# A change to a kernel

A Trainium2 kernel in Tile. Each change is traced through the code before it is run; then its result is given, and at the end why.

## The inputs

From the reference program:

~~~python
kernel_name = 'mk_conv_seq_d4_conv_nchw512_2cd87b'
~~~

The reference program's inputs, by name, type and shape:

~~~text
x: float32 [4, 512, 32, 32]
L0_conv_Wp: float32 [1536, 512]
L0_conv_bp: float32 [1536]
L0_conv_Wo: float32 [512, 512]
L0_conv_bo: float32 [512]
L1_conv_wq: float32 [64, 512]
L1_conv_bq: float32 [64]
L1_conv_wk: float32 [64, 512]
L1_conv_bk: float32 [64]
L1_conv_wv: float32 [512, 512]
L1_conv_bv: float32 [512]
L1_conv_gamma: float32 [1]
L2_conv_norm_w: float32 [512]
L2_conv_w_qkv: float32 [1536, 512]
L2_conv_b_qkv: float32 [1536]
L2_conv_w_proj: float32 [512, 512]
L2_conv_b_proj: float32 [512]
L3_conv_norm_w: float32 [512]
L3_conv_norm_b: float32 [512]
L3_conv_qkv_w: float32 [1536, 512]
L3_conv_qkv_b: float32 [1536]
L3_conv_proj_w: float32 [512, 512]
L3_conv_proj_b: float32 [512]
~~~

## The kernel

This version passes the check below. Parts that the changes do not touch are left out, as marked.

~~~python
import itertools
from contextlib import ExitStack
import numpy as np
import concourse.bacc as bacc
import concourse.bass as bass
import concourse.tile as tile
from concourse import mybir
from concourse._compat import with_exitstack
from concourse.bass_utils import run_bass_kernel_spmd
from concourse.masks import make_identity
F32 = mybir.dt.float32
AF = mybir.ActivationFunctionType
ALU = mybir.AluOpType
AX = mybir.AxisListType
P = 128
B = 4
C = 512
S = 1024
NC = C // P
NT = S // P
TB = 512
NTB = S // TB
QT = TB // P
M = 64
# ... lines 25 to 37 left out
COL = {}
for _name, _n in COLS:
    COL[_name] = sum(n for _, n in COLS[: len(COL)])
NCOLS = sum(n for _, n in COLS)
@with_exitstack
def general_path(ctx: ExitStack, tc: tile.TileContext, d: dict, out: bass.AP):
    nc = tc.nc
    const = ctx.enter_context(tc.tile_pool(name="const", bufs=1))
    xpool = ctx.enter_context(tc.tile_pool(name="xpool", bufs=1))
    wpool = ctx.enter_context(tc.tile_pool(name="wpool", bufs=1))
    work = ctx.enter_context(tc.tile_pool(name="work", bufs=1))
    small = ctx.enter_context(tc.tile_pool(name="small", bufs=4))
# ... lines 50 to 53 left out
    def acc_tile():
        return ps_acc.tile([P, TB], F32, tag="acc", name="acc")
    def load_wqkv(src, split=False):
        t = wpool.tile([P, NC, 3 * C], F32, tag="wqkv", name="wqkv")
# ... lines 58 to 63 left out
        t = wpool.tile([P, NC, C], F32, tag="wo", name="wo")
        nc.sync.dma_start(t, src.rearrange("(c p) o -> p c o", p=P))
        return t
    xs = [xpool.tile([P, NC, S], F32, tag=f"x{b}", name=f"x{b}") for b in range(B)]
    xin = d["x"].rearrange("b (c p) s -> b p c s", p=P)
    xout = out.rearrange("b (c p) s -> b p c s", p=P)
    cols = const.tile([P, NCOLS], F32, name="cols")
    nc.sync.dma_start(cols, d["cols"])
    wqkv, wview = load_wqkv(d["wqkv0"], split=True)
# ... lines 73 to 75 left out
    wo = load_wo(d["wo0"])
    for b in range(1, B):
        nc.sync.dma_start(xs[b], xin[b])
    wqk1 = work.tile([P, NC, 2 * M], F32, tag="xn", bufs=2, name="wqk1")
    nc.sync.dma_start(wqk1, d["wqk1"].rearrange("(c p) o -> p c o", p=P))
    wv1 = work.tile([P, NC, C], F32, tag="xn", bufs=2, name="wv1")
# ... lines 82 to 104 left out
    def col(name, c, p0=0, p1=P):
        return cols[p0:p1, COL[name] + c : COL[name] + c + 1]
    def project_qkv(wqkv, bias, scale, src):
        q = work.tile([P, NC, S], F32, tag="q", name="q")
        k = work.tile([P, NC, S], F32, tag="k", name="k")
        v = work.tile([P, NT, C], F32, tag="v", name="v")
        for tb in range(NTB):
            xb = src(tb)
            for o in range(2 * NC):
                ps = acc_tile()
                for c in range(NC):
                    nc.tensor.matmul(
                        ps, lhsT=wqkv[:, c, bass.ts(o, P)], rhs=xb[:, c, :],
                        start=(c == 0), stop=(c == NC - 1),
                    )
                if o < NC:
                    nc.vector.tensor_scalar(
                        q[:, o, bass.ts(tb, TB)], ps, col(bias, o), scale, ALU.add, ALU.mult
                    )
                else:
                    nc.scalar.activation(
                        k[:, o - NC, bass.ts(tb, TB)], ps, AF.Identity, bias=col(bias, o)
                    )
            for t in range(QT):
                ps = acc_tile()
                for c in range(NC):
                    nc.tensor.matmul(
                        ps, lhsT=xb[:, c, bass.ts(t, P)], rhs=wqkv[:, c, 2 * C : 3 * C],
                        start=(c == 0), stop=(c == NC - 1),
                    )
                if t % 2:
                    nc.scalar.copy(v[:, tb * QT + t, :], ps)
                else:
                    nc.vector.tensor_copy(v[:, tb * QT + t, :], ps)
        return q, k, v
    def attention(b, q, k, v, heads, bias, wo, bo, hooks, last):
        hd = C // heads
# ... lines 142 to 150 left out
        def scores(i):
            qb, h, t = items[i]
            chunks, p0, p1 = head_rows(h)
# ... lines 154 to 171 left out
        def transposes(i):
            qb, h, t = items[i]
            if t == 0:
                pts[qb, h] = [
                    work.tile([P, NT // 2, TB], F32, tag="pt", bufs=3, name="pt") for _ in range(2)
                ]
            pr = probs.pop(i)
            for half in range(2):
# ... lines 180 to 182 left out
                dst = pts[qb, h][half][:, :, bass.ts(t, P)]
# ... lines 184 to 187 left out
        def values(qb, h):
            pt = pts.pop((qb, h))
            if h == 0:
                ots[qb] = work.tile([P, NC, TB], F32, tag="ot", name="ot")
            chunks, p0, p1 = head_rows(h)
            for c in chunks:
# ... lines 194 to 201 left out
                nc.scalar.activation(
                    ots[qb][p0:p1, c, :], ps[p0:p1, :], AF.Identity,
                    bias=col(bias, 2 * NC + c, p0, p1),
                )
        def project_out(qb):
            ot = ots.pop(qb)
            for o in range(NC):
# ... lines 209 to 214 left out
                xv = x[:, o, bass.ts(qb, TB)]
# ... lines 216 to 235 left out
    def attention_layer(wqkv, wo, bias, bo, heads, norm=None, after_qkv=None, last=False):
        scale = float(C // heads) ** -0.5
        steps = NTB * heads * QT
        ready = {}
        def normed(b, tb):
            ready[b, tb] = norm(b, tb)
# ... lines 242 to 244 left out
        for b in range(B):
            if norm is None:
                src = lambda tb: xs[b][:, :, bass.ts(tb, TB)]
            else:
                src = lambda tb: ready.pop((b, tb))
            q, k, v = project_qkv(wqkv, bias, scale, src)
            hooks = {}
# ... lines 252 to 258 left out
    wqkv = load_wqkv(d["wqkv2"])
    wo = load_wo(d["wo2"])
    bv1 = work.tile([P, C], F32, tag="pr", bufs=2, name="bv1")
    nc.sync.dma_start(bv1, d["bv1"].partition_broadcast(P))
    def softplus(z, e, u, l):
        nc.vector.scalar_tensor_tensor(e, z, -1.0, z, ALU.mult, ALU.min)
        nc.scalar.activation(e, e, AF.Exp)
        nc.vector.tensor_scalar(u, e, 1.0, None, ALU.add)
        nc.scalar.activation(l, u, AF.Ln)
        nc.vector.scalar_tensor_tensor(u, u, 1.0, e, ALU.subtract, ALU.subtract)
        nc.vector.tensor_tensor(l, l, u, ALU.subtract)
        nc.vector.scalar_tensor_tensor(z, z, 0.0, l, ALU.max, ALU.add)
    def linear_attention(b):
# ... lines 272 to 274 left out
        for tb in range(NTB):
# ... lines 276 to 285 left out
        ps = acc_tile()
# ... lines 287 to 310 left out
        kv = work.tile([M, C], F32, tag="pt", bufs=3, name="kv")
        ps = acc_tile()
# ... lines 313 to 318 left out
        ps = acc_tile()
# ... lines 320 to 324 left out
        for tb in range(NTB):
# ... lines 326 to 328 left out
            rd = work.tile([M, TB], F32, tag="pt", bufs=3, name="rd")
            nc.vector.reciprocal(rd, ps[:M, :])
            nc.vector.tensor_tensor(qv, qv, rd, ALU.mult)
            for o in range(NC):
                ps = acc_tile()
                nc.tensor.matmul(ps, lhsT=kv[:, bass.ts(o, P)], rhs=qv, start=True, stop=True)
                xv = x[:, o, bass.ts(tb, TB)]
# ... lines 336 to 340 left out
    def layer_norm(b, tb):
        x = xs[b][:, :, bass.ts(tb, TB)]
        xn = work.tile([P, NC, TB], F32, tag="xn", bufs=2, name="ln")
# ... lines 344 to 356 left out
        nc.scalar.activation(rstd, var, AF.Sqrt, bias=eps, scale=1.0 / C)
# ... lines 358 to 363 left out
    wqkv3 = []
# ... lines 365 to 369 left out
    def group_norm(b, tb):
        x = xs[b]
        if tb == 0:
# ... lines 373 to 396 left out
            nc.vector.tensor_tensor(a, a, cols[:, COL["nw3"] : COL["nw3"] + NC], ALU.mult)
            nc.vector.tensor_tensor(sh, gm, a, ALU.mult)
            nc.vector.tensor_tensor(sh, cols[:, COL["nb3"] : COL["nb3"] + NC], sh, ALU.subtract)
            affine[b] = a, sh
        a, sh = affine[b]
        xn = work.tile([P, NC, TB], F32, tag="xn", bufs=2, name="gn")
        for c in range(NC):
            nc.vector.tensor_scalar(
                xn[:, c, :], x[:, c, bass.ts(tb, TB)], a[:, c : c + 1], sh[:, c : c + 1],
                ALU.mult, ALU.add,
            )
        return xn
    wo = load_wo(d["wo3"])
    attention_layer(wqkv3[0], wo, "bqkv3", "bo3", heads=4, norm=group_norm, last=True)
@with_exitstack
def plain_path(ctx: ExitStack, tc: tile.TileContext, d: dict, out: bass.AP, count):
    nc = tc.nc
    const = ctx.enter_context(tc.tile_pool(name="const", bufs=1))
    xpool = ctx.enter_context(tc.tile_pool(name="xpool", bufs=1))
    wpool = ctx.enter_context(tc.tile_pool(name="wpool", bufs=1))
    work = ctx.enter_context(tc.tile_pool(name="work", bufs=1))
    small = ctx.enter_context(tc.tile_pool(name="small", bufs=2))
# ... lines 419 to 421 left out
    def acc_tile():
        return ps_acc.tile([P, TB], F32, tag="acc", name="acc")
    def two_tile(name):
        return ps_sc.tile([P, 2, TB], F32, tag="sc", name=name)
    def row_tile(name):
        return work.tile([P, TB], F32, tag="row", bufs=3, name=name)
    def pt_tile(name):
# ... lines 429 to 434 stand in the diff
        t = wpool.tile([P, NC, 3 * C], F32, tag="wqkv", name="wqkv")
        nc.sync.dma_start(t, src.rearrange("(c p) o -> p c o", p=P))
        return t
    def load_wo(src):
# ... lines 439 to 448 stand in the diff
    wqkv0 = wpool.tile([P, NC, 3 * C], F32, tag="wqkv", name="wqkv")
    wview = d["wqkv0"].rearrange("(c p) o -> p c o", p=P)
    for c in range(NC):
        nc.sync.dma_start(xs[0][:, c, :TB], xin[0, :, c, :TB])
# ... lines 453 to 462 stand in the diff
    wv1 = chunks_tile("xn", "wv1", 2)
    nc.sync.dma_start(wv1, d["wv1"].rearrange("(c p) o -> p c o", p=P))
    block1 = chunks_tile("xn", "block1", 2)
    wqk1 = block1[:, 0, :].rearrange("p (c o) -> p c o", c=NC)
    nc.sync.dma_start(wqk1, d["wqk1"].rearrange("(c p) o -> p c o", p=P))
    feat = block1[:, 1:3, :].rearrange("p a s -> p (a s)")
    kv = block1[:, 3, :]
    bv1 = const.tile([P, C], F32, name="bv1")
    nc.sync.dma_start(bv1, d["bv1"].partition_broadcast(P))
# ... lines 472 to 474 left out
    nc.sync.dma_start(gamma, d["gamma"].partition_broadcast(P))
# ... lines 476 to 481 left out
    UNITS = B * NTB * (NC + 1 + NC)
# ... lines 483 to 494 left out
    def col(name, c, p0=0, p1=P):
        return cols[p0:p1, COL[name] + c : COL[name] + c + 1]
    def product(ps, lhs, rhs):
        for c in range(NC):
            nc.tensor.matmul(ps, lhsT=lhs(c), rhs=rhs(c), start=(c == 0), stop=(c == NC - 1))
    later, pieces = [], []
    def tick():
        for item in later:
            item[0] -= 1
        while later and later[0][0] <= 0:
            later.pop(0)[1]()
    def slot():
        tick()
        if pieces:
            pieces.pop(0)()
    def flush():
        while later:
# ... lines 512 to 584 stand in the diff
            ]
            for i, (f, o) in enumerate(order):
# ... lines 587 to 637 stand in the diff
        pair = hd < P
        x = xs[b]
        groups = NC // nk
        nsteps = NT if pair else NT // 2
        steps = [
            (qb, g, i) for qb in range(NTB) for g in range(groups) for i in range(nsteps)
        ]
        pts, accs, rds, outs, ots = {}, {}, {}, {}, {}
        half = lambda i: slice(i * P // 2, (i + 1) * P // 2)
        def scores(n):
            qb, g, i = steps[n]
            ps = two_tile("sc")
            if pair:
                for h, s in itertools.product(range(2), range(2)):
                    nc.tensor.matmul(
                        ps[half(h), s, :], lhsT=key(g, i)[half(s), half(h)],
                        rhs=q[half(s), g, bass.ts(qb, TB)], start=True, stop=True,
# ... lines 655 to 663 left out
            pt = pt_tile("pt")
            nc.scalar.activation(pt, ps, AF.Exp, scale=scale)
            pts[n] = pt
            if i == 1:
                accs[qb, g] = acc = sum_tile("sum")
                nc.vector.tensor_tensor(acc, pts[n - 1], pt, ALU.add)
            elif i > 1:
                acc = accs[qb, g]
                nc.vector.tensor_tensor(acc, acc, pt, ALU.add)
            if i == nsteps - 1 and not pair:
                nc.vector.tensor_tensor(acc[:, 0, :], acc[:, 0, :], acc[:, 1, :], ALU.add)
        def values(n):
            qb, g, i = steps[n]
            pt = pts.pop(n)
            if i == 0:
                outs[qb, g] = [acc_tile() for _ in range(2 if pair else nk)]
            if pair:
# ... lines 681 to 687 stand in the diff
                    if g == 0:
                        ots[qb] = chunks_tile("ot", "ot")
                    lower, upper = outs.pop((qb, g))
                    o = ots[qb][:, g, :]
                    nc.scalar.copy(o, lower)
                    nc.vector.tensor_tensor(o, o, upper, ALU.add)
                return
            for s in range(2):
                j = 2 * i + s
# ... lines 697 to 703 stand in the diff
            acc = accs.pop((qb, g))
            ps = acc_tile() if groups > 1 else two_tile("rowsum")[:, 0, :]
            if pair:
                upper = acc_tile()
                for s, r in itertools.product(range(2), range(2)):
                    nc.tensor.matmul(
                        (ps, upper)[r][half(s), :], lhsT=ones[half(r), :hd],
                        rhs=acc[half(r), s, :], start=True, stop=True,
                    )
                lower, ps = ps, row_tile("rs")
                nc.scalar.copy(ps, lower)
# ... lines 715 to 717 left out
            rd = rds[qb, g] = row_tile("rd")
            nc.vector.reciprocal(rd, ps)
            n = next(unit)
            nc.vector.tensor_reduce(tops[:, 0, n : n + 1], ps, AX.X, ALU.max)
            nc.vector.tensor_reduce(tops[:, 1, n : n + 1], rd, AX.X, ALU.max)
        def normalise(qb, g):
            rd = rds.pop((qb, g))
            if wo is None:
                for m, o in enumerate(outs.pop((qb, g))):
                    t = row_tile("t")
                    nc.vector.tensor_tensor(t, o, rd, ALU.mult)
                    xv = x[:, m, bass.ts(qb, TB)]
                    nc.vector.scalar_tensor_tensor(
                        xv, t, bo[:, m : m + 1], xv, ALU.add, ALU.add
                    )
            else:
                if g == 0 and not pair:
                    ots[qb] = chunks_tile("ot", "ot")
                for m, o in enumerate([ots[qb][:, g, :]] if pair else outs.pop((qb, g))):
# ... lines 737 to 743 stand in the diff
            ot = ots.pop(qb)
            for o in range(NC):
                ps = acc_tile()
                product(ps, lambda c: wo[:, c, bass.ts(o, P)], lambda c: ot[:, c, :])
                finish(qb, o, ps)
        def end_program(qb):
            ot = ots.pop(qb)
            two = [two_tile("out") for _ in range(NC // 2)]
            for o in range(NC):
                for c in range(NC - 1):
                    nc.tensor.matmul(
                        two[o // 2][:, o % 2, :], lhsT=wo[:, c, bass.ts(o, P)], rhs=ot[:, c, :],
# ... lines 756 to 758 left out
            for o in sorted(range(NC), key=lambda o: o % 2):
                ps = two[o // 2][:, o % 2, :]
                nc.tensor.matmul(
                    ps, lhsT=wo[:, NC - 1, bass.ts(o, P)], rhs=ot[:, NC - 1, :],
# ... lines 763 to 767 left out
        for m in range(0, len(steps) + 2, per):
# ... lines 769 to 771 left out
            for n in range(m, m + per):
                if n >= 2:
# ... lines 774 to 778 left out
                    tick()
                    if final and pair:
                        later.append([1, lambda qb=qb, g=g: (sum_rows(qb, g), normalise(qb, g))])
                    elif final:
                        normalise(qb, g)
                    if n - 2 == len(steps) - 1 and end is not None:
                        flush()
                        end_program(qb)
                    elif final and g == groups - 1 and wo is not None:
                        later.append([2 * per + 1, lambda qb=qb: project_out(qb)])
                if parts:
                    parts.pop(0)()
                if n in hooks:
                    parts.extend(hooks[n]())
        while parts:
            parts.pop(0)()
    def softplus(z, e, u, l):
        nc.vector.scalar_tensor_tensor(e, z, -1.0, z, ALU.mult, ALU.min)
        nc.scalar.activation(e, e, AF.Exp)
        nc.vector.tensor_scalar(u, e, 1.0, None, ALU.add)
        nc.scalar.activation(l, u, AF.Ln)
# ... lines 800 to 806 stand in the diff
        def features(tb):
            if tb == 0:
                t["ps"] = two_tile("feat")
            product(
                t["ps"][:, tb, :], lambda c: wqk1[:, c, :], lambda c: x[:, c, bass.ts(tb, TB)]
# ... lines 812 to 824 stand in the diff
        def transpose_x(i):
            ps = two_tile("xt")
            for s in range(2):
                for c in range(NC):
# ... lines 829 to 835 stand in the diff
                nc.scalar.copy(t["xt", i], ps)
        def transpose_keys():
            ps = two_tile("keys")[:, 0, :]
            for j in range(NT):
                nc.tensor.transpose(ps[:, bass.ts(j, M)], feat[M:, bass.ts(j, P)], ident[M:, M:])
            kf = row_tile("kf")
            nc.scalar.copy(kf, ps)
            t["kf"] = kf.rearrange("p (t m) -> p t m", m=M)
            part = t["part"] = small.tile([P, 2, M], F32, tag="kpart", bufs=1, name="kpart")
            nc.vector.tensor_reduce(
                part[:, 0, :], kf.rearrange("p (t m) -> p m t", m=M), AX.X, ALU.add
            )
            nc.vector.tensor_copy(part[:, 1, :], part[:, 0, :])
        def keys_times_x(i):
            if i == 0:
                t["kx"] = acc_tile()
            xt = t.pop(("xt", i))
            for s in range(2):
                nc.tensor.matmul(
                    t["kx"][s * M : (s + 1) * M, :], lhsT=t["kf"][:, 2 * i + s, :],
                    rhs=xt[:, s, :], start=(i == 0), stop=(i == NT // 2 - 1),
                )
            if i == NT // 2 - 1:
                kx = row_tile("kx")
                nc.scalar.copy(kx, t["kx"])
                t["kx"] = kx
        def sum_keys():
            ps = two_tile("ksum")[:, 0, :M]
            nc.tensor.matmul(
                ps, lhsT=t["part"].rearrange("p a m -> p (a m)"), rhs=ones[:, :M],
# ... lines 866 to 884 left out
        def transpose_kx():
            ps = two_tile("kxt")[:, 0, :]
            for c in range(NC):
                nc.tensor.transpose(ps[:, bass.ts(c, P)], t["kx"][:, bass.ts(c, P)], ident)
            halves = row_tile("kxh")
            nc.scalar.copy(halves, ps)
            h = halves.rearrange("p (c a m) -> p c a m", c=NC, m=M)
            kxt = t["kxt"] = row_tile("kxt").rearrange("p (c a m) -> p c a m", c=NC, m=M)
# ... lines 893 to 896 left out
        def keys_times_values():
            ps = two_tile("kv")[:, 0, :]
            product(
                ps, lambda c: t["kxt"][:, c].rearrange("p a m -> p (a m)"), lambda c: wv1[:, c, :]
            )
            nc.vector.scalar_tensor_tensor(kv, bv1, t["kcol"], ps, ALU.mult, ALU.add)
        def update(tb):
            ps = [two_tile("upd") for _ in range(NC // 2)]
            for o in range(NC):
                h = slice(o % 2 * M, (o % 2 + 1) * M)
                nc.tensor.matmul(
                    ps[o // 2][:, o % 2, :], lhsT=kv[h, bass.ts(o, P)],
                    rhs=feat[h, bass.ts(tb, TB)], start=True, stop=True,
                )
            for o in range(NC):
                xv = x[:, o, bass.ts(tb, TB)]
                nc.vector.scalar_tensor_tensor(
                    xv, ps[o // 2][:, o % 2, :], t["gate"][:, o : o + 1], xv, ALU.mult, ALU.add
                )
# ... lines 916 to 934 stand in the diff
        x = xs[b][:, :, bass.ts(tb, TB)]
        t = {}
        def add():
            s = t["s"] = row_tile("s")
            nc.vector.tensor_tensor(s, x[:, 0, :], x[:, 1, :], ALU.add)
            for c in range(2, NC):
                nc.vector.tensor_tensor(s, s, x[:, c, :], ALU.add)
        def center():
            xn = tiles[tb]
            t["ps"] = two_tile("lnsums")
            mean = t["ps"][:, 0, :]
            nc.tensor.matmul(mean, lhsT=ones, rhs=t["s"], start=True, stop=True)
            for c in range(NC):
                nc.vector.scalar_tensor_tensor(
                    xn[:, c, :], mean, -1.0 / C, x[:, c, :], ALU.mult, ALU.add
                )
            for c in range(NC):
                sq = row_tile("sq")
                nc.scalar.activation(sq, xn[:, c, :], AF.Square)
# ... lines 954 to 957 left out
        def scale():
            xn = tiles[tb]
            var = t["ps"][:, 1, :]
            nc.tensor.matmul(var, lhsT=ones, rhs=t["sq"], start=True, stop=True)
            rstd = row_tile("rstd")
            nc.scalar.activation(rstd, var, AF.Sqrt, bias=eps, scale=1.0 / C)
# ... lines 964 to 970 left out
    def group_norm(b, tb, xn):
# ... lines 972 to 981 left out
        def means():
            ps = two_tile("gmean")[:, 0, : 2 * NC]
# ... lines 984 to 986 left out
            gs = t["gs"] = small.tile([P, NC, 2], F32, tag="gs", bufs=1, name="gs")
            nc.vector.tensor_copy(gs.rearrange("p c s -> p (c s)"), ps)
            dm = t["dm"] = small.tile([P, NC], F32, tag="dm", bufs=1, name="dm")
            nc.vector.tensor_tensor(dm, mv[:, :, 0], gs[:, :, 0], ALU.subtract)
            nc.vector.tensor_tensor(dm, dm, dm, ALU.mult)
        def variances():
            gm, gv = t["gs"][:, :, 0], t["gs"][:, :, 1]
            ps = two_tile("gvar")[:, 0, :NC]
            nc.tensor.matmul(ps, lhsT=g, rhs=t["dm"], start=True, stop=True)
            a = small.tile([P, NC], F32, tag="ga", name="ga")
            sh = small.tile([P, NC], F32, tag="gb", name="gb")
            nc.vector.tensor_tensor(a, ps, gv, ALU.add)
            nc.scalar.activation(a, a, AF.Sqrt, bias=eps)
            nc.vector.reciprocal(a, a)
            nc.vector.tensor_tensor(a, a, cols[:, COL["nw3"] : COL["nw3"] + NC], ALU.mult)
            nc.vector.tensor_tensor(sh, gm, a, ALU.mult)
            nc.vector.tensor_tensor(sh, cols[:, COL["nb3"] : COL["nb3"] + NC], sh, ALU.subtract)
            affine[b] = a, sh
        def scale():
            a, sh = affine[b]
            for c in range(NC):
                nc.vector.tensor_scalar(
# ... lines 1009 to 1015 stand in the diff
        nc.vector.tensor_scalar(ok, tops.rearrange("p a n -> p (a n)"), LIMIT, None, ALU.is_le)
        row = const.tile([P, 1], F32, name="row")
        nc.vector.tensor_reduce(row, ok, AX.X, ALU.min)
        ps = acc_tile()
# ... lines 1020 to 1038 stand in the diff
                return [t[:, tb, :, :] for tb in range(NTB)]
            return [chunks_tile("xn", "ln", 2) for _ in range(NTB)]
        def fold(ps, left, right, o):
            product(ps, lambda c: w2[:, left + c, bass.ts(o, P)], lambda c: right[:, c, :])
        wk = w2[:, NC : 2 * NC, :]
        two = two_tile("g")
        gps = {o: two[:, o, :] for o in range(2)}
        for o in gps:
            fold(gps[o], 0, wk, o)
        xn = normed_tiles(0)
        norms = [layer_norm(0, tb, xn) for tb in range(NTB)]
        norms[0][0]()
        tick()
        norms[0][1]()
        rows = sum_tile("rows")[:1]
        def bias_row(i, part, w):
            ps = acc_tile()[:1, :]
            product(ps, lambda c: col("bqkv2", part + c), lambda c: w[:, c, :])
            nc.scalar.copy(rows[:, i, :], ps)
# ... lines 1058 to 1066 stand in the diff
            if ps is None:
                ps = acc_tile()
                fold(ps, 0, wk, o)
            nc.scalar.copy(gq[:, o, :], ps)
            if o not in gps:
                slot()
        hv = w2[:, :NC, :]
        for o in range(NC):
            ps = acc_tile()
            fold(ps, 2 * NC, wo2, o)
            nc.scalar.copy(hv[:, o, :], ps)
            slot()
            if o == 1:
                bias_row(1, 2 * NC, wo2)
        ps = acc_tile()
# ... lines 1082 to 1084 left out
                    ps[:, s * NC + o : s * NC + o + 1], lhsT=rows[:, s, bass.ts(o, P)],
                    rhs=ones[:1, :1], start=True, stop=True,
                )
        uq = const.tile([P, NC], F32, name="uq")
        nc.vector.tensor_copy(uq, ps[:, :NC])
        bo2 = const.tile([P, NC], F32, name="bo2")
        nc.vector.tensor_tensor(
# ... lines 1092 to 1104 stand in the diff
                lambda i, j, o: gq[:, 2 * j : 2 * j + 2, bass.ts(i * half + o, P)],
                normed(xn),
                lambda i, o: uq[:, i * half + o : i * half + o + 1],
                lambda i, tb, o: q[:, i * half + o, bass.ts(tb, TB)],
# ... lines 1109 to 1136 stand in the diff
                xn = after
        def group_normed(b, tb, ready):
            ready[tb] = chunks_tile("xn", "gn", 2)
            return group_norm(b, tb, ready[tb])
        ready = {0: first}
# ... lines 1142 to 1150 stand in the diff
                ready = {}
                for tb in range(NTB):
                    hooks[NT + tb * NT] = (
# ... lines 1154 to 1160 stand in the diff
def conv_seq(ctx: ExitStack, tc: tile.TileContext, d: dict, out: bass.AP):
    nc = tc.nc
    flag = ctx.enter_context(tc.tile_pool(name="flag", bufs=1))
    count = flag.tile([1, 1], mybir.dt.int32, name="count")
    plain_path(tc, d, out, count)
    good = nc.values_load(count, min_val=0, max_val=P)
    with tc.If(good < P):
        general_path(tc, d, out)
def kernel(**inputs):
    f = {n: np.asarray(a) for n, a in inputs.items()}
    t = lambda a: np.ascontiguousarray(a.T)
# ... lines 1172 to 1183 left out
    arrays = {
        "x": np.ascontiguousarray(f["x"].reshape(B, C, S)),
        "cols": t(np.concatenate(vectors).reshape(NCOLS, P)),
        "wqkv0": t(by_part(f["L0_conv_Wp"])),
        "wo0": t(f["L0_conv_Wo"]),
        "wqk1": t(np.concatenate([f["L1_conv_wq"], f["L1_conv_wk"]])),
        "wv1": t(f["L1_conv_wv"]),
        "bq1": np.ascontiguousarray(f["L1_conv_bq"].reshape(M, 1)),
        "bk1": np.ascontiguousarray(f["L1_conv_bk"]),
        "bv1": np.ascontiguousarray(f["L1_conv_bv"]),
        "gamma": np.ascontiguousarray(f["L1_conv_gamma"]),
        "wqkv2": t(f["L2_conv_w_qkv"]),
        "wo2": t(f["L2_conv_w_proj"]),
        "wqkv3": t(f["L3_conv_qkv_w"]),
        "wo3": t(f["L3_conv_proj_w"]),
        "bqk1": np.ascontiguousarray(
            np.concatenate([f["L1_conv_bq"], f["L1_conv_bk"]]).reshape(2 * M, 1)
# ... lines 1201 to 1206 stand in the diff
    d = {
        n: nc.dram_tensor(f"in_{n}", a.shape, mybir.dt.from_np(a.dtype), kind="ExternalInput").ap()
        for n, a in arrays.items()
    }
    out = nc.dram_tensor("out_0", (B, C, S), F32, kind="ExternalOutput").ap()
    with tile.TileContext(nc) as tc:
        conv_seq(tc, d, out)
    r = run_bass_kernel_spmd(nc, [{f"in_{n}": a for n, a in arrays.items()}], core_ids=[0])
    return np.asarray(r.results[0]["out_0"]).reshape(B, C, 32, 32)
~~~

## The check

Each version is built for the chip and then run in the instruction-level simulator with its race detector on. The run must end, and the outputs must be finite and agree with the reference within bounds. A version can fail by a data race, a semaphore race, a deadlock, NaN or inf, wrong values, a read of memory that it has not written, or a refusal by the build. The simulator fills memory that was never written with NaN and refuses most reads of bytes that still belong to an earlier tile. Tile gives a tile its slot at its first write; tiles of one tag take their slots in the order in which the code first writes them, while other ready work may be reordered; a deadlock over slots is found when the kernel is built. The race detector takes semaphore waits and drains, with what follows from them, as order. Queue order serves between TensorE's matmuls and transposes, except in the row-tile case below; on another engine it does not order a compute instruction's write after an earlier compute instruction's read, whatever the distance. It also counts as data races, when nothing orders them, two engines on one PSUM bank and 32-partition quadrant, reads included; two matmuls from different row tiles of one tiling mode into one bank and quadrant; and two Pool instructions in which different Q7 cores both read or both write the same 16 partitions, the cores being counted from each operand's start partition. A wait on an engine's compute instruction covers its earlier compute instructions. Most reads of SBUF or PSUM bytes last written under another tensor's name are refused, padding included.

## Change 1, to the kernel above

~~~diff
--- before.py
+++ after.py
@@ -429,6 +429,8 @@
         return work.tile([P, 2, TB], F32, tag="pt", bufs=4, name=name)
     def sum_tile(name):
         return work.tile([P, 2, TB], F32, tag="sum", bufs=2, name=name)
+    def v_tiles():
+        return [work.tile([P, 2, C], F32, tag=f"v{i}", name=f"v{i}") for i in range(NT // 2)]
     def chunks_tile(tag, name, bufs=1):
         return work.tile([P, NC, TB], F32, tag=tag, bufs=bufs, name=name)
     def load_wqkv(src):
@@ -439,10 +441,22 @@
         t = wpool.tile([P, NC, C], F32, tag="wo", name="wo")
         nc.sync.dma_start(t, src.rearrange("(c p) o -> p c o", p=P))
         return t
-    def load_bv(src):
-        t = wpool.tile([P, C], F32, tag="bv", name="bv")
-        nc.sync.dma_start(t, src.partition_broadcast(P))
-        return t
+    def load_bias(bv, wo, tiles):
+        w = wo.rearrange("(c p) i -> p c i", p=P)
+        row = row_tile("bv")
+        nc.sync.dma_start(row, bv.partition_broadcast(P))
+        for i, t in enumerate(tiles):
+            nc.sync.dma_start(t, w[:, 2 * i : 2 * i + 2, :])
+        return row, tiles
+    def values_bias(name, loaded):
+        row, tiles = loaded
+        bo = small.tile([P, NC], F32, tag=name, bufs=1, name=name)
+        for i, t in enumerate(tiles):
+            for s in range(2):
+                nc.gpsimd.tensor_tensor(t[:, s, :], t[:, s, :], row, ALU.mult)
+            nc.vector.tensor_reduce(bo[:, 2 * i : 2 * i + 2], t, AX.X, ALU.add)
+        nc.vector.tensor_tensor(bo, bo, cols[:, COL[name] : COL[name] + NC], ALU.add)
+        return bo
     xs = [xpool.tile([P, NC, S], F32, tag=f"x{b}", name=f"x{b}") for b in range(B)]
     xin = d["x"].rearrange("b (c p) s -> b p c s", p=P)
     xout = out.rearrange("b (c p) s -> b p c s", p=P)
@@ -453,10 +467,10 @@
         nc.sync.dma_start(wqkv0[:, c, :C], wview[:, c, :C])
     cols = const.tile([P, NCOLS], F32, name="cols")
     nc.sync.dma_start(cols, d["cols"])
-    for part in range(1, 3):
-        nc.sync.dma_start(wqkv0[:, :, bass.ts(part, C)], wview[:, :, bass.ts(part, C)])
-    bv0 = load_bv(d["bv0"])
+    nc.sync.dma_start(wqkv0[:, :, C : 2 * C], wview[:, :, C : 2 * C])
     nc.sync.dma_start(xs[0][:, :, TB:], xin[0, :, :, TB:])
+    nc.sync.dma_start(wqkv0[:, :, 2 * C :], wview[:, :, 2 * C :])
+    loaded0 = load_bias(d["bv0"], d["wo0n"], v_tiles()[:2])
     wo0 = load_wo(d["wo0"])
     for b in range(1, B):
         nc.sync.dma_start(xs[b], xin[b])
@@ -512,73 +526,99 @@
             later.pop(0)[1]()
         while pieces:
             pieces.pop(0)()
-    def sum_inputs(spare, inputs):
-        t = [spare[:, 2 * i : 2 * i + 2, :] for i in range(4)]
+    def sum_inputs(tiles, inputs):
+        t = tiles
         nc.vector.tensor_tensor(t[0], inputs(0, 1), inputs(0, 0), ALU.subtract)
         nc.vector.tensor_tensor(t[1], inputs(1, 1), t[0], ALU.subtract)
         nc.vector.tensor_tensor(t[2], inputs(1, 1), inputs(0, 1), ALU.subtract)
         nc.vector.tensor_tensor(t[3], inputs(1, 0), t[1], ALU.subtract)
         return t
-    def seven_products(n, weights, inputs, bias, dst, sums, held=False):
-        add, sub = ALU.add, ALU.subtract
-        def sum_weights(o):
-            w = lambda i, j: weights(i, j, o)
-            s = sum_tile("ws").rearrange("p a (c m) -> p (a c) m", m=P)
-            s1, s2, s3, s4 = (s[:, 2 * i : 2 * i + 2, :] for i in range(4))
-            nc.gpsimd.tensor_tensor(s1, w(1, 0), w(1, 1), add)
-            nc.gpsimd.tensor_tensor(s2, s1, w(0, 0), sub)
-            nc.gpsimd.tensor_tensor(s3, w(0, 0), w(1, 0), sub)
-            nc.gpsimd.tensor_tensor(s4, w(0, 1), s2, sub)
-            return s1, s2, s3, s4
-        def mult(ps, lhs, rhs, start=True, stop=True):
-            for m in range(2):
-                nc.tensor.matmul(
-                    ps, lhsT=lhs[:, m, :], rhs=rhs[:, m, :], start=(start and m == 0),
-                    stop=(stop and m == 1), skip_group_check=True,
-                )
+    def sum_weights(s, w):
+        nc.gpsimd.tensor_tensor(s[0], w(1, 0), w(1, 1), ALU.add)
+        nc.gpsimd.tensor_tensor(s[1], s[0], w(0, 0), ALU.subtract)
+        nc.gpsimd.tensor_tensor(s[2], w(0, 0), w(1, 0), ALU.subtract)
+        nc.gpsimd.tensor_tensor(s[3], w(0, 1), s[1], ALU.subtract)
+        return s
+    def block_sums(w):
+        s = sum_tile("ws").rearrange("p a (c m) -> p (a c) m", m=P)
+        return sum_weights([s[:, 2 * i : 2 * i + 2, :] for i in range(4)], w)
+    def tokens_moving(ps, w, x, m, o, start, stop):
+        nc.tensor.matmul(
+            ps, lhsT=w[:, m, :], rhs=x[:, m, :], start=start, stop=stop, skip_group_check=True
+        )
+    def seven_products(
+        n, weights, inputs, bias, dst, sums, ws=None, matmul=tokens_moving, view=lambda ps: ps,
+        slots=0, held=False, first=False,
+    ):
         stt = nc.vector.scalar_tensor_tensor
-        one, five, seven, ws = {}, {}, {}, {}
-        def p1(o):
-            one[o] = two_tile("first")[:, 0, :] if held and o < 2 else acc_tile()
-            mult(one[o], weights(0, 0, o), inputs(0, 0), stop=False)
-            nc.scalar.copy(dst(0, 1, o), one[o])
-        def p2(o):
-            mult(one[o], weights(0, 1, o), inputs(1, 0), start=False)
-            nc.scalar.activation(dst(0, 0, o), one.pop(o), AF.Identity, bias=bias(0, o))
+        one, five, seven, made = {}, {}, {}, {}
+        inner = lambda o: block_sums(lambda i, j: weights(i, j, o))
+        def mult(o, ps, w, x, start=True, stop=True, ms=(0, 1)):
+            for m in ms:
+                matmul(ps, w, x, m, o, start and m == 0, stop and m == 1)
+        def join(out, ps, i, o, other):
+            if bias is None:
+                nc.vector.tensor_tensor(out, view(ps), other, ALU.add)
+            else:
+                stt(out, view(ps), bias(i, o), other, ALU.add, ALU.add)
+        def p1(o, ms=(0, 1)):
+            if 0 in ms:
+                one[o] = two_tile("first")[:, 0, :] if held and o < 2 else acc_tile()
+            mult(o, one[o], weights(0, 0, o), inputs(0, 0), stop=False, ms=ms)
+            if 1 in ms:
+                nc.scalar.copy(dst(0, 1, o), view(one[o]))
+        def p2(o, ms=(0, 1)):
+            mult(o, one[o], weights(0, 1, o), inputs(1, 0), start=False, ms=ms)
+            if 1 in ms and bias is None:
+                nc.scalar.copy(dst(0, 0, o), view(one.pop(o)))
+            elif 1 in ms:
+                nc.scalar.activation(dst(0, 0, o), one.pop(o), AF.Identity, bias=bias(0, o))
         def p3(o):
-            mult(five[o], ws[o][3], inputs(1, 1), start=False)
-            stt(dst(0, 1, o), five.pop(o), bias(0, o), dst(0, 1, o), add, add)
+            mult(o, five[o], made[o][3], inputs(1, 1), start=False)
+            join(dst(0, 1, o), five.pop(o), 0, o, dst(0, 1, o))
         def p4(o):
-            mult(seven[o], weights(1, 1, o), t4, start=False)
-            stt(dst(1, 0, o), seven.pop(o), bias(1, o), dst(0, 1, o), add, add)
+            mult(o, seven[o], weights(1, 1, o), t[3], start=False)
+            join(dst(1, 0, o), seven.pop(o), 1, o, dst(0, 1, o))
         def p5(o):
             five[o] = acc_tile()
-            mult(five[o], ws[o][0], t1, stop=False)
-            stt(dst(1, 1, o), five[o], bias(1, o), dst(1, 1, o), add, add)
+            mult(o, five[o], made[o][0], t[0], stop=False)
+            join(dst(1, 1, o), five[o], 1, o, dst(1, 1, o))
         def p6(o):
             ps = acc_tile()
-            mult(ps, ws[o][1], t2)
-            nc.vector.tensor_tensor(dst(0, 1, o), dst(0, 1, o), ps, add)
+            mult(o, ps, made[o][1], t[1])
+            nc.vector.tensor_tensor(dst(0, 1, o), dst(0, 1, o), view(ps), ALU.add)
         def p7(o):
             seven[o] = acc_tile()
-            mult(seven[o], ws[o][2], t3, stop=False)
-            nc.vector.tensor_tensor(dst(1, 1, o), dst(0, 1, o), seven[o], add)
+            mult(o, seven[o], made[o][2], t[2], stop=False)
+            nc.vector.tensor_tensor(dst(1, 1, o), dst(0, 1, o), view(seven[o]), ALU.add)
+        if first:
+            for f in (p1, p2):
+                for m in range(2):
+                    for o in range(n):
+                        f(o, (m,))
+            for o in range(2):
+                made[o] = inner(o)
+            t = sums()
+        else:
+            calls = [(p1, 0), (p1, 1), (p2, 0), (p2, 1)]
+            if n > 2:
+                calls += [(p1, 2), (p1, 3), (p2, 2), (p2, 3)]
+            for i, (f, o) in enumerate(calls):
+                f(o)
+                if i < 2:
+                    made[o] = (ws or inner)(o)
+                if i == 1:
+                    tick()
+                if i == min(5, len(calls) - 1):
+                    t = sums()
+                    while later:
+                        later.pop(0)[1]()
+                if i % 2 and i // 2 >= len(calls) // 2 - slots:
+                    slot()
         for a in range(0, n, 2):
             for o in (a, a + 1):
-                p1(o)
-                if a == 0:
-                    ws[o] = sum_weights(o)
-            if a == 0:
-                tick()
-            for o in (a, a + 1):
-                p2(o)
-        t1, t2, t3, t4 = sums()
-        while later:
-            later.pop(0)[1]()
-        for a in range(0, n, 2):
-            for o in (a, a + 1):
-                if o not in ws:
-                    ws[o] = sum_weights(o)
+                if o not in made:
+                    made[o] = inner(o)
             order = [
                 (p6, a), (p7, a), (p6, a + 1), (p5, a), (p4, a), (p7, a + 1), (p3, a), (p5, a + 1),
                 (p4, a + 1), (p3, a + 1),
@@ -587,51 +627,64 @@
                 f(o)
                 if i % 2:
                     slot()
-    def project_qkv(wqkv, bv, bias, src, first=False, held=False):
-        q = work.tile([P, NC, S], F32, tag="q", name="q")
-        k = work.tile([P, NC, S], F32, tag="k", name="k")
-        v = work.tile([P, NT, C], F32, tag="v", name="v")
-        if first:
-            for tb in range(NTB):
-                xb = src(tb)
-                qps = {o: acc_tile() for o in range(NC)}
-                for c in range(NC):
-                    for o in range(NC):
-                        nc.tensor.matmul(
-                            qps[o], lhsT=wqkv[:, c, bass.ts(o, P)], rhs=xb[:, c, :],
-                            start=(c == 0), stop=(c == NC - 1),
-                        )
-                for o in range(2 * NC):
-                    if o < NC:
-                        nc.vector.tensor_scalar(
-                            q[:, o, bass.ts(tb, TB)], qps[o], col(bias, o), None, ALU.add
-                        )
-                    else:
-                        ps = acc_tile()
-                        product(ps, lambda c: wqkv[:, c, bass.ts(o, P)], lambda c: xb[:, c, :])
-                        nc.scalar.activation(
-                            k[:, o - NC, bass.ts(tb, TB)], ps, AF.Identity, bias=col(bias, o)
-                        )
-        else:
-            inputs = lambda j, tb: src(tb)[:, 2 * j : 2 * j + 2, :]
-            seven_products(
-                NC,
-                lambda i, j, o: wqkv[:, 2 * j : 2 * j + 2, i * C + o * P : i * C + (o + 1) * P],
-                inputs,
-                lambda i, o: col(bias, i * NC + o),
-                lambda i, tb, o: (q, k)[i][:, o, bass.ts(tb, TB)],
-                lambda: sum_inputs(v, inputs),
-                held,
-            )
+    def weights_moving(ps, w, x, m, o, start, stop):
+        for r in range(2):
+            nc.tensor.matmul(
+                ps[:, bass.ts(r, C // 2)], lhsT=x[:, m, bass.ts(2 * o + r, P)], rhs=w[:, m, :],
+                start=(start and r == 0), stop=stop, skip_group_check=True,
+            )
+    def project_v(vt, w, inputs, sums, room):
+        weights = lambda i, j: w[:, 2 * j : 2 * j + 2, i * C // 2 : (i + 1) * C // 2]
+        halves = room.rearrange("p c (a m) -> p c a m", a=2)
+        ws = sum_weights([halves[:, i] for i in range(NC)], weights)
+        seven_products(
+            2,
+            lambda i, j, o: weights(i, j),
+            inputs,
+            None,
+            lambda i, tb, o: vt[2 * tb + o][:, :, i * C // 2 : (i + 1) * C // 2],
+            lambda: sums,
+            lambda o: ws,
+            weights_moving,
+            lambda ps: ps.rearrange("p (r m) -> p r m", r=2),
+            slots=2,
+        )
+    def project_v_plain(vt, w, src):
         for t in range(NT):
             ps = acc_tile()
             xb = src(t // QT)
-            product(
-                ps, lambda c: xb[:, c, bass.ts(t % QT, P)], lambda c: wqkv[:, c, 2 * C : 3 * C]
-            )
-            nc.vector.tensor_tensor(v[:, t, :], ps, bv, ALU.add)
+            product(ps, lambda c: xb[:, c, bass.ts(t % QT, P)], lambda c: w[:, c, :])
+            if t % 2:
+                nc.scalar.copy(vt[t // 2][:, t % 2, :], ps)
+            else:
+                nc.vector.tensor_copy(vt[t // 2][:, t % 2, :], ps)
             slot()
-        return q, k, v
+    def project_qkv(wqkv, bias, src, vt, first=False, held=False):
+        q = work.tile([P, NC, S], F32, tag="q", name="q")
+        k = work.tile([P, NC, S], F32, tag="k", name="k")
+        inputs = lambda j, tb: src(tb)[:, 2 * j : 2 * j + 2, :]
+        made = []
+        def sums():
+            made.extend(sum_inputs([pt_tile("t") for _ in range(4)], inputs))
+            return made
+        seven_products(
+            NC,
+            lambda i, j, o: wqkv[:, 2 * j : 2 * j + 2, i * C + o * P : i * C + (o + 1) * P],
+            inputs,
+            lambda i, o: col(bias, i * NC + o),
+            lambda i, tb, o: (q, k)[i][:, o, bass.ts(tb, TB)],
+            sums,
+            slots=1,
+            held=held,
+            first=first,
+        )
+        assert len(pieces) <= 7
+        wv = wqkv[:, :, 2 * C :]
+        if held:
+            project_v_plain(vt, wv, src)
+        else:
+            project_v(vt, wv, inputs, made, chunks_tile("ot", "ws"))
+        return q, k
     def attention(b, q, key, v, heads, scale, wo, bo, hooks={}, last=False, end=None):
         hd = C // heads
         nk = max(1, hd // P)
@@ -681,7 +734,7 @@
                 for s, r in itertools.product(range(2), range(2)):
                     nc.tensor.matmul(
                         outs[qb, g][r][half(s), :],
-                        lhsT=v[half(r), i, g * P + s * hd : g * P + (s + 1) * hd],
+                        lhsT=v[i // 2][half(r), i % 2, g * P + s * hd : g * P + (s + 1) * hd],
                         rhs=pt[half(r), s, :], start=(i == 0), stop=(i == NT - 1),
                     )
                 if i == NT - 1:
@@ -697,7 +750,7 @@
                 for m, ps in enumerate(outs[qb, g]):
                     c0 = (g * nk + m) * P
                     nc.tensor.matmul(
-                        ps, lhsT=v[:, j, c0 : c0 + P], rhs=pt[:, s, :],
+                        ps, lhsT=v[j // 2][:, j % 2, c0 : c0 + P], rhs=pt[:, s, :],
                         start=(j == 0), stop=(j == NT - 1),
                     )
         def sum_rows(qb, g):
@@ -737,7 +790,7 @@
                     nc.vector.tensor_tensor(ots[qb][:, g * nk + m, :], o, rd, ALU.mult)
         def finish(qb, o, ps):
             xv = x[:, o, bass.ts(qb, TB)]
-            nc.vector.scalar_tensor_tensor(xv, ps, col(bo, o), xv, ALU.add, ALU.add)
+            nc.vector.scalar_tensor_tensor(xv, ps, bo[:, o : o + 1], xv, ALU.add, ALU.add)
             if wo is not None and last:
                 nc.sync.dma_start(xout[b, :, o, bass.ts(qb, TB)], xv)
         def project_out(qb):
@@ -800,7 +853,7 @@
         nc.vector.scalar_tensor_tensor(u, u, 1.0, e, ALU.subtract, ALU.subtract)
         nc.vector.tensor_tensor(l, l, u, ALU.subtract)
         nc.vector.scalar_tensor_tensor(z, z, 0.0, l, ALU.max, ALU.add)
-    def linear_attention(b):
+    def linear_attention(b, scratch):
         x = xs[b]
         t = {}
         flat = lambda tile: tile.rearrange("p a s -> p (a s)")
@@ -812,13 +865,13 @@
             )
             if tb == NTB - 1:
                 nc.scalar.activation(feat, flat(t.pop("ps")), AF.Identity, bias=bqk1)
-                softplus(feat, flat(pt_tile("e")), flat(pt_tile("u")), flat(pt_tile("l")))
+                softplus(feat, *(flat(scratch(i)) for i in range(3)))
         def gates():
             gate = t["gate"] = small.tile([P, NC], F32, tag="gate", name="gate")
             gsum = small.tile([P, NC], F32, tag="gsum", name="gsum")
             nc.vector.tensor_reduce(gate, x, AX.X, ALU.max)
             for c in range(NC):
-                copy = flat(pt_tile("copy"))
+                copy = flat(scratch(3))
                 nc.scalar.activation(copy, x[:, c, :], AF.Identity, accum_out=gsum[:, c : c + 1])
             nc.vector.scalar_tensor_tensor(gate, gsum, 1.0 / S, gate, ALU.mult, ALU.add)
             nc.vector.tensor_scalar(gate, gate, gamma, None, ALU.mult)
@@ -829,7 +882,7 @@
                     nc.tensor.transpose(
                         ps[:, s, bass.ts(c, P)], x[:, c, bass.ts(2 * i + s, P)], ident
                     )
-            t["xt", i] = pt_tile("xt")
+            t["xt", i] = scratch((i + 3) % 4)
             if i % 2:
                 nc.vector.tensor_copy(t["xt", i], ps)
             else:
@@ -916,19 +969,21 @@
         def both(*fs):
             return lambda: [f() for f in fs]
         return [
+            gates,
             lambda: features(0),
             lambda: features(1),
             lambda: transpose_x(0),
             lambda: transpose_x(1),
             lambda: transpose_x(2),
-            gates,
             transpose_keys,
             lambda: transpose_x(3),
             both(lambda: keys_times_x(0), lambda: keys_times_x(1)),
             both(lambda: keys_times_x(2), lambda: keys_times_x(3), sum_keys),
             divide_queries,
             transpose_kx,
+            lambda: None,
             keys_times_values,
+            lambda: None,
             *[lambda tb=tb: update(tb) for tb in range(NTB)],
         ]
     def layer_norm(b, tb, tiles):
@@ -1009,7 +1064,8 @@
                     xn[:, c, :], x[:, c, bass.ts(tb, TB)], a[:, c : c + 1], sh[:, c : c + 1],
                     ALU.mult, ALU.add,
                 )
-        return [means, variances, scale] if tb == 0 else [scale]
+        idle = lambda: None
+        return [means, idle, variances, idle, scale] if tb == 0 else [scale]
     def verdict():
         assert next(unit) == UNITS
         ok = const.tile([P, 2 * UNITS], F32, name="ok")
@@ -1020,19 +1076,19 @@
         nc.tensor.matmul(ps[:1, :1], lhsT=row, rhs=ones[:, :1], start=True, stop=True)
         nc.vector.tensor_copy(count, ps[:1, :1])
     with tc.manual_schedule(engines={mybir.EngineType.PE}):
+        bo0 = values_bias("bo0", loaded0)
         for b in range(B):
+            vt = v_tiles()
             if b > 0:
-                pieces.extend([lambda: None] + linear_attention(b - 1))
-            q, k, v = project_qkv(
-                wqkv0, bv0, "bqkv0", lambda tb: xs[b][:, :, bass.ts(tb, TB)], first=(b == 0)
+                pieces.extend(linear_attention(b - 1, lambda i: vt[i]))
+            q, k = project_qkv(
+                wqkv0, "bqkv0", lambda tb: xs[b][:, :, bass.ts(tb, TB)], vt, first=(b == 0)
             )
             flush()
             if b == B - 1:
                 w2 = wpool.tile([P, 3 * NC, C], F32, tag="wqkv", name="w2")
                 nc.sync.dma_start(w2, d["w2"].rearrange("(c p) o -> p c o", p=P))
-            attention(
-                b, q, lambda c, j: k[:, c, bass.ts(j, P)], v, 8, 64.0**-0.5, wo0, "bo0"
-            )
+            attention(b, q, lambda c, j: k[:, c, bass.ts(j, P)], vt, 8, 64.0**-0.5, wo0, bo0)
         def normed_tiles(b):
             if b % 2 == 0:
                 t = work.tile([P, NTB, NC, TB], F32, tag="k", name="ln")
@@ -1058,9 +1114,9 @@
         bias_row(0, 0, wk)
         flush()
         wo2 = load_wo(d["wo2"])
-        lin = linear_attention(B - 1)
+        lin = linear_attention(B - 1, lambda i: pt_tile("l1"))
         norms[1][0]()
-        pieces.extend([norms[0][2], norms[1][1], lin[0], lin[1], norms[1][2], *lin[2:]])
+        pieces.extend([norms[0][2], norms[1][1], *lin[:2], norms[1][2], *lin[2:]])
         gq = chunks_tile("ot", "gq")
         for o in range(NC):
             ps = gps.get(o)
@@ -1092,13 +1148,17 @@
             bo2, ps[:, NC : 2 * NC], cols[:, COL["bo2"] : COL["bo2"] + NC], ALU.add
         )
         wo3 = load_wo(d["wo3"])
-        bv3 = load_bv(d["bv3"])
-        spare = w2[:, NC:, :]
+        spare = [w2[:, NC + 2 * i : NC + 2 * i + 2, :] for i in range(4)]
         normed = lambda xn: lambda j, tb: xn[tb][:, 2 * j : 2 * j + 2, :]
-        sums = lambda: sum_inputs(spare, normed(xn))
+        made = []
         for b in range(B):
             q = work.tile([P, NC, S], F32, tag="q", name="q")
-            v = work.tile([P, NT, C], F32, tag="v", name="v")
+            vt = v_tiles()
+            after = normed_tiles(b + 1)
+            def sums():
+                if b == 0:
+                    made.extend(sum_inputs(spare, normed(xn)))
+                return made
             half = NC // 2
             seven_products(
                 half,
@@ -1109,28 +1169,26 @@
                 sums,
                 held=(b > 0),
             )
-            for t in range(NT):
-                ps = acc_tile()
-                product(
-                    ps, lambda c: xn[t // QT][:, c, bass.ts(t % QT, P)], lambda c: hv[:, c, :]
-                )
-                nc.vector.tensor_copy(v[:, t, :], ps)
-                slot()
+            if b == 0:
+                project_v_plain(vt, hv, lambda tb: xn[tb])
+            else:
+                project_v(vt, hv, normed(xn), made, after[0])
             flush()
             hooks = {}
             if b + 1 < B:
-                after = normed_tiles(b + 1)
                 for tb in range(NTB):
                     hooks[3 * tb] = lambda tb=tb: layer_norm(b + 1, tb, after)
-                made = []
-                hooks[6] = lambda: [lambda: made.extend(sum_inputs(spare, normed(after)))]
-                sums = lambda made=made: made
+                hooks[6] = lambda: [lambda: sum_inputs(spare, normed(after))]
             else:
                 wqkv3 = load_wqkv(d["wqkv3"])
                 first = chunks_tile("ot", "gn")
                 hooks[1] = lambda: group_norm(0, 0, first)
+                loaded3 = load_bias(
+                    d["bv3"], d["wo3n"], [after[1][:, 2 * i : 2 * i + 2, :] for i in range(2)]
+                )
+                bo3 = values_bias("bo3", loaded3)
             attention(
-                b, q, lambda c, j: xn[j // QT][:, c, bass.ts(j % QT, P)], v, 1, float(C) ** -0.5,
+                b, q, lambda c, j: xn[j // QT][:, c, bass.ts(j % QT, P)], vt, 1, float(C) ** -0.5,
                 None, bo2, hooks,
             )
             if b + 1 < B:
@@ -1142,9 +1200,8 @@
         for part in group_normed(0, 1, ready):
             part()
         for b in range(B):
-            q, k, v = project_qkv(
-                wqkv3, bv3, "bqkv3", lambda tb: ready[tb], held=(b == 0)
-            )
+            vt = v_tiles()
+            q, k = project_qkv(wqkv3, "bqkv3", lambda tb: ready[tb], vt, held=(b == 0))
             flush()
             hooks = {}
             if b + 1 < B:
@@ -1154,7 +1211,7 @@
                         lambda tb=tb, ready=ready: group_normed(b + 1, tb, ready)
                     )
             attention(
-                b, q, lambda c, j: k[:, c, bass.ts(j, P)], v, 4, 128.0**-0.5, wo3, "bo3", hooks,
+                b, q, lambda c, j: k[:, c, bass.ts(j, P)], vt, 4, 128.0**-0.5, wo3, bo3, hooks,
                 True, verdict if b == B - 1 else None,
             )
 @with_exitstack
@@ -1201,6 +1258,8 @@
         ),
         "bv0": np.ascontiguousarray(by_part(f["L0_conv_bp"]).ravel()[2 * C :]),
         "w2": np.ascontiguousarray(f["L2_conv_w_qkv"]),
+        "wo0n": np.ascontiguousarray(f["L0_conv_Wo"]),
+        "wo3n": np.ascontiguousarray(f["L3_conv_proj_w"]),
         "bv3": np.ascontiguousarray(f["L3_conv_qkv_b"][2 * C :]),
     }
     nc = bacc.Bacc("TRN2", target_bir_lowering=False, num_devices=1)
~~~

### Trace

1. The hunks, in order.
- `v_tiles`: four tags `v0..v3`, [128,2,512] fp32, `bufs=1`, replacing tag `v`.
- `load_bias`/`values_bias` replace `load_bv`: a `row` tile (tag `row`, 3 slots), Wo in two tiles, Pool multiply, DVE reduce into `bo`.
- Load order changed; `loaded0` uses `v0`, `v1`.
- `seven_products` generalised (`ws`, `matmul`, `view`, `slots`, `first`); p1/p2 of all `o` come first.
- `project_v` (two halves per PSUM bank), `project_v_plain`; input sums move to four `pt` tiles; weight sums go to `room`; `assert len(pieces) <= 7`.
- `attention` indexes `v[i // 2]`; `bo` is a tile.
- `linear_attention` takes `scratch`; pieces reordered, now 17.
- `group_norm` gains idles.
- Layer 2: `after = normed_tiles(b + 1)` every trip, `made` fixed to `spare`, `loaded3` in `after[1]`.
- New inputs `wo0n`, `wo3n`.

2. Is the bias fold right? Softmax rows sum to 1, so bv passes through as Wo·bv. `t[p,s,i]` = Wo[(2i+s)·128+p, i] times `row`, reduced over X, gives `bo[p,c]`, the layout of `cols`. Pool touches only SBUF from partition 0. `row` is read at once by `values_bias`. Closed.

3. Does the assert hold? Layer 0, b=1: 17 pieces. `calls` has 8 entries; slot when i is odd and i//2 ≥ 4−1=3: only i=7, one slot. The two `a` trips give 5 slots each. 11 popped, 6 left; 6 ≤ 7.

4. Do scratch uses of `vt` end before V is written? Pieces 1–11: gates (vt3), two features (vt0–2), xt0→vt3, xt1→vt0, xt2→vt1, keys, xt3→vt2, then both `keys_times_x` as pieces 9 and 10. All four xt are distinct and read before `project_v` writes `vt[2]` in p1(0). Pieces 12–17 use `row` and `sc` tiles only, so V is not overwritten.

5. PSUM `acc` pressure. With `first`, four `acc` tiles are live, as many as the removed `qps`. `t["kx"]` lives from piece 9 (after p5(2)) to piece 10: five[2], seven[2], kx, and the p6(3) tile, whose join is already issued; then seven[2] ends, seven[3] starts: at most four. The pool line is left out.

6. Two groups in one bank in `weights_moving`: `start=(start and r == 0)`. Sequence: m0r0 start clears the bank's bits; m0r1 has clear bits and overwrites; m1 and the later p2/p3/p4 accumulate. The Trainium skill, PSUM — Partial Sum Buffer, gives this as a working idiom for disjoint columns, here 0:256 and 256:512. Index check: `x[:, m, ts(2o+r)]` is token tile tb·4+2o+r; `vt[2tb+o][:, r]` is tile 2(2tb+o)+r, the same. Winograd sums use w(i,j) with i the output half, j the contraction half; shapes [128,2,256] from `halves[:, i]`. `view(ps)` is [128,2,256] like `dst`.

7. `pt` slots: four sums fill all 4 slots through `project_v`. No piece in that span calls `pt_tile` in layer 0; attention's first `pt` follows their last matmul. With `held` in layer 3 `made` is simply finished earlier. The last `linear_attention` uses fresh `pt_tile`: four xt live, `keys_times_x` frees them, exactly 4.

8. Tag `ot` (1 slot) for `ws`. `sum_weights` writes `ws` at the start of `project_v`; the previous `ots` must be fully read first. The previous attention's final `project_out` is appended to `later` with count 2·per+1, at the last m trip; nothing printed flushes it inside `attention`. In the next `seven_products`, `while later` at i=5 runs it before `project_v`. So ot precedes ws in program order. Layer 3, b=0: `first` holds `ot` as input, and `held` takes the plain path, avoiding `ws`. No cycle.

9. Do deferred steps read overwritten data? Deferred `sum_rows`/`normalise`/`project_out` read `sum`, `ots`, `x`, not q, k or vt. In layer 0, `gates` is the first piece and reads `xs[b-1]` at the slot of i=7, after `while later` at i=5 has finished x. `block_sums` at i=0,1 takes both `sum` slots: inner(0) at i=0, before `tick()` at i=1. The old code also made ws[0], ws[1] before its `tick()`; a pending `sum_rows` holds one `acc` sum slot, so ws1's Pool write waits for that matmul, issued on PE at the tick. PE before it runs only p1(0), p1(1), which use plain weights. No cycle.

10. Layer 2 `after`. b=0: xn on tag `k`, after on `xn`×2. Tag `xn` still holds `wv1` and `block1`, but `after` is first written in hooks after `flush()`. b=1: xn on `xn`, `after` on `k`; `project_v` writes `ws` into `after[0]`; the earlier `k` tile was last read by attention 0. b=2: xn on `k`, after[0] on `xn`: written first as room, then by layer norm tb 0, after[1] next; creation order kept; the earlier pair was finished by attention 1. b=3: `normed_tiles(4)` is on `k`, `after[0]` is room, `after[1][:, 2i:2i+2]` is [128,2,512] for Wo3; written by DMA before use. Layer 3's `k` follows. `t[:, tb]` slices of c are contiguous, so `rearrange` holds.

11. `made` in layer 2: for b>0 `hooks[6]` rewrites `spare`, the same APs. `project_v` reads them before attention rewrites them; `hv = w2[:, :NC]` is untouched. At b=3 `load_wqkv` replaces `w2` after `project_v`. With n=2, `calls` has 4 entries, `sums()` at i=3; in `project_v`, slots=2 gives slots at i=1,3. `lambda: sums` binds the argument list. Correct.

12. `row` for bv3 at b=3: allocated after `flush()`, written by DMA, read at once by Pool. Deferred `normalise` of attention 2 was drained earlier. One slot, short-lived. `bo0`, `bo3` tags add 32 bytes each; `bv` (2 KiB) is removed; v0–v3 total 16 KiB as `v` did. Space shrinks.

13. `group_norm` idles. The direct loop is for tb=1, `[scale]`. For tb=0 via hooks: five parts popped one per step from n=1 (layer 2 has 8 steps plus 2: n=0..9), done by n=6. Layer 3: hooks at n=8 and 16; parts of tb 0 pop at 9–13, before tb 1 needs `affine`. x for b+1 is final since layer 2.

14. Layer 0, b=0, `first=True`: p1 reads `inputs(0,0)` and Q weights, loaded per chunk; p2 reads `inputs(1,0)`; K weights and tb 1 are DMA-written before `inner` and `sums`. `stop` falls on m=1 of p2. The copy of `one[o]` mid-group is ordered by Tile before p2. In-place `join` with one PSUM input is legal. The loaded0 `v_tiles()` call creates `v2`, `v3` tiles never written; a slot comes only at first write, so they take none. How the builder treats an unaccessed tile is not in the printed lines.

15. Weighing. No certain fault follows. The riskiest new access is the two-halves accumulation in `weights_moving`, closed by `start=(start and r == 0)`. Next are slot cycles on `ot`, `pt`, `sum` under the fixed PE order, the one on `ot` closed by `while later` at i=5. Rounding from Winograd on V stays fp32. The forecast is a pass; a slot deadlock is the likeliest alternative.

Verdict before the run: it passes the check (chance of passing: 66 in 100).

### Result

The version passed the check. It also gave the right result on a Trainium2 chip.

## Why change 1 passed

A near version deadlocked:

~~~text
DeadlockException: Deadlock detected!
Tile wqkv_6985 (needed by I-6986, InstDMACopy from kernel.py::438) is waiting for a slot of tag 'wqkv' (without tag= or offset=, a tile's tag is its name) of pool 'wpool' (bufs=1); all of that tag's slots are held by w2_4328.
Tile ln_5467 (needed by I-5593, InstTensorTensor from kernel.py::539) is waiting for a slot of tag 'xn' of pool 'work' (bufs=2); all of that tag's slots are held by block1_113, wv1_111.
Tile ln_6009 (needed by I-6072, InstTensorTensor from kernel.py::539) is waiting for a slot of tag 'k' of pool 'work' (bufs=1); all of that tag's slots are held by ln_5263.
[cut]
~~~

From that version to this one:

~~~diff
--- before.py
+++ after.py
@@ -1170,5 +1170,8 @@
                 held=(b > 0),
             )
-            project_v(vt, hv, normed(xn), made, after[0])
+            if b == 0:
+                project_v_plain(vt, hv, lambda tb: xn[tb])
+            else:
+                project_v(vt, hv, normed(xn), made, after[0])
             flush()
             hooks = {}
~~~

The tightest place is layer 2, b=0, where `after = normed_tiles(b + 1)` sits on tag `xn` (`bufs=2`). Both slots are still held by `wv1` and `block1`, which `keys_times_values` and `update` of the last `linear_attention` read.

By the printed `slot()` calls, 20 pieces are queued (3 + 17). The `gq` loop pops 2, the `hv` loop 4 and `seven_products` 5, which leaves 9.

In the near version `project_v(vt, hv, normed(xn), made, after[0])` starts with `sum_weights` writing `after[0]`. Line 539 of the message is the `s[2]` write in `sum_weights`, so this is I-5593 on `ln_5467`, waiting for an `xn` slot "held by block1_113, wv1_111". Only two more pieces pop before `p6(0)`, whose matmul needs those sums. The matmuls that free the slots are the 6th, 8th and 9th remaining pieces, so they come behind `p6(0)` in the order fixed by `tc.manual_schedule(engines={mybir.EngineType.PE})`. That closes the cycle. The waits on `k` and `wqkv` are likely consequences of it.

The deciding rule comes from the check's statement and the message: a tile takes its slot at its first write and, when all of its tag's slots are held, waits until a holder is released. Here `if b == 0: project_v_plain(...)` needs no room tile. Its 8 slots and `flush()` issue all 9 pieces before the `layer_norm` hooks first write `after`. The near version gave no program, so nothing reached a chip.

The trace in hindsight. Step 10 decided it: `xn` still holds `wv1` and `block1`, and `after` is first written after `flush()`. It did not quote `if b == 0`, and step 15 ranked slot cycles below `weights_moving` without naming `xn`.

Step 5 is false in "piece 9 (after p5(2))". Slots 7 to 11 follow p7(2), p5(2), p7(3), p5(3) and p3(3), so piece 9 follows p7(3), with five[2], seven[3] and kx open.

Step 4 is false in "use `row` and `sc` tiles only". Those pieces also read `wv1` and `feat` and write `kv` and `x`, and `wv1` and `block1`, of which `feat` and `kv` are views, are the holders in the near deadlock.

Step 12 is false in "Deferred `normalise` of attention 2": with one head `pair` is false, so `normalise` is called at once. Step 13 is false in "from n=1": the hook at n=1 adds its parts after that step's pop, so they pop at n=2 to 6.

Steps 4, 5, 7 and 8 rested on left-out lines. The pass settles the `acc` slot count and the unwritten `v2`, `v3` tiles.

To carry over. When a change moves a tile's first write earlier on a tag whose slots are all held, under a manually fixed PE order, count the deferred pieces popped so far. Check that the holders' last PE readers are issued before the first matmul that needs the new tile.
